# Linear-attention block and ternary feed-forward, each with residual and layer norm

A Trainium2 kernel in Tile, and a series of changes to it. Each change is traced through the code, then its result is given.

The kernel loops over 16 sequences in three stages: `stage_a` projects and exponentiates queries and keys, `stage_b` forms the attention output and first layer norm, and `stage_c` runs the ternary feed-forward and second layer norm. Most matmul operands are held as a high and a low F32R tile, made by `split`, so that two or three matmul terms recover the precision. TensorE writes PSUM through four tags of two one-bank slots, while VectorE and ScalarE evacuate it and, with GpSimd, split and normalise. SBUF comes from the pools `const`, `act` and `small`, where tiles of one tag share a fixed number of slots and weight staging borrows tags that the stages use later. Tracked reads and writes generate the semaphores, and a tile takes a slot only once all accesses to that slot's earlier tile are done.

## The reference

~~~python
import numpy as np
import jax
import jax.numpy as jnp
def _softmax(x, axis=-1):
    return jax.nn.softmax(x, axis=axis)
def _gelu(x):
    return jax.nn.gelu(x, approximate=True)
def _silu(x):
    return jax.nn.silu(x)
def _sigmoid(x):
    return jax.nn.sigmoid(x)
def _layernorm(x, axis=-1, eps=1e-05):
    m = jnp.mean(x, axis=axis, keepdims=True)
    v = jnp.var(x, axis=axis, keepdims=True)
    return (x - m) / jnp.sqrt(v + eps)
def _scatter_add(tgt, idx, src, axis=0):
    return tgt.at[idx].add(src)
def _segment_sum(src, seg, n):
    return jax.ops.segment_sum(src, seg, n)
kernel_name = 'mk_seq_postln_d1_jaxref_r4_168f1f'
def setup_inputs(seed: int=0):
    np.random.seed(seed)
    _w = jnp.asarray
    def _L0_attn_setup():
        import jax, jax.numpy as jnp
        import numpy as np
        EMBED_DIM = 256
        NUM_HEADS = 16
        HEAD_DIM = EMBED_DIM // NUM_HEADS
        def _kernel_exp(x):
            return jnp.exp(x - jnp.max(x, axis=-1, keepdims=True))
        key = jax.random.key(seed)
        ks = jax.random.split(key, 9)
        s = 1.0 / np.sqrt(EMBED_DIM)
        inp = {'x': jax.random.normal(ks[0], (4, 2048, EMBED_DIM), dtype=jnp.float32)}
        for i, name in enumerate(['q', 'k', 'v', 'o']):
            inp[f'W{name}'] = jax.random.uniform(ks[1 + 2 * i], (EMBED_DIM, EMBED_DIM), jnp.float32, -s, s)
            inp[f'b{name}'] = jax.random.uniform(ks[2 + 2 * i], (EMBED_DIM,), jnp.float32, -s, s)
        return inp
    _L0_attn_in = _L0_attn_setup()
    def _L0_ffn_setup():
        import jax, jax.numpy as jnp
        import numpy as np
        EPS = 1e-05
        def _quantize(W):
            gamma = jnp.mean(jnp.abs(W))
            return jnp.clip(jnp.round(W / (gamma + EPS)), -1.0, 1.0)
        key = jax.random.key(seed)
        k_x, k_w1, k_b1, k_w2, k_b2 = jax.random.split(key, 5)
        n_embd = 256
        d_ff = 4 * n_embd
        B, S = (4, 1024)
        bound1 = 1.0 / np.sqrt(n_embd)
        bound2 = 1.0 / np.sqrt(d_ff)
        x = jax.random.normal(k_x, (B, S, n_embd), dtype=jnp.float32)
        W1 = jax.random.uniform(k_w1, (d_ff, n_embd), jnp.float32, -bound1, bound1)
        b1 = jax.random.uniform(k_b1, (d_ff,), jnp.float32, -bound1, bound1)
        W2 = jax.random.uniform(k_w2, (n_embd, d_ff), jnp.float32, -bound2, bound2)
        b2 = jax.random.uniform(k_b2, (n_embd,), jnp.float32, -bound2, bound2)
        return {'x': x, 'W1': W1, 'b1': b1, 'W2': W2, 'b2': b2}
    _L0_ffn_in = _L0_ffn_setup()
    _d = {'L0_attn_x': _L0_attn_in['x'], 'L0_attn_Wq': _L0_attn_in['Wq'], 'L0_attn_bq': _L0_attn_in['bq'], 'L0_attn_Wk': _L0_attn_in['Wk'], 'L0_attn_bk': _L0_attn_in['bk'], 'L0_attn_Wv': _L0_attn_in['Wv'], 'L0_attn_bv': _L0_attn_in['bv'], 'L0_attn_Wo': _L0_attn_in['Wo'], 'L0_attn_bo': _L0_attn_in['bo'], 'L0_ffn_W1': _L0_ffn_in['W1'], 'L0_ffn_b1': _L0_ffn_in['b1'], 'L0_ffn_W2': _L0_ffn_in['W2'], 'L0_ffn_b2': _L0_ffn_in['b2']}
    _x0 = _d['L0_attn_x']
    _d['L0_attn_x'] = jax.random.normal(jax.random.fold_in(jax.random.key(seed), 1), (16, 512, 256), dtype=_x0.dtype)
    del _x0
    return _d
def reference(L0_attn_x, L0_attn_Wq, L0_attn_bq, L0_attn_Wk, L0_attn_bk, L0_attn_Wv, L0_attn_bv, L0_attn_Wo, L0_attn_bo, L0_ffn_W1, L0_ffn_b1, L0_ffn_W2, L0_ffn_b2):
    def _L0_attn_ref(x, Wq, bq, Wk, bk, Wv, bv, Wo, bo):
        import jax, jax.numpy as jnp
        import numpy as np
        EMBED_DIM = 256
        NUM_HEADS = 16
        HEAD_DIM = EMBED_DIM // NUM_HEADS
        def _kernel_exp(x):
            return jnp.exp(x - jnp.max(x, axis=-1, keepdims=True))
        b, s, e = x.shape
        def proj(W, bias):
            return (x @ W.T + bias).reshape(b, s, NUM_HEADS, HEAD_DIM).transpose(0, 2, 1, 3)
        q = proj(Wq, bq)
        k = proj(Wk, bk)
        v = proj(Wv, bv)
        q_kern = _kernel_exp(q)
        k_kern = _kernel_exp(k)
        kv = jnp.einsum('bhsd,bhse->bhde', k_kern, v)
        k_sum = jnp.sum(k_kern, axis=2)
        denom = jnp.einsum('bhqd,bhd->bhq', q_kern, k_sum) + 1e-06
        y = jnp.einsum('bhqd,bhde->bhqe', q_kern, kv) / denom[..., None]
        y = y.transpose(0, 2, 1, 3).reshape(b, s, e)
        return y @ Wo.T + bo
    def _L0_ffn_ref(x, W1, b1, W2, b2):
        import jax, jax.numpy as jnp
        import numpy as np
        EPS = 1e-05
        def _quantize(W):
            gamma = jnp.mean(jnp.abs(W))
            return jnp.clip(jnp.round(W / (gamma + EPS)), -1.0, 1.0)
        Wq1 = _quantize(W1)
        Wq2 = _quantize(W2)
        h = jax.nn.relu(jnp.einsum('bsd,fd->bsf', x, Wq1) + b1)
        out = jnp.einsum('bsf,df->bsd', h, Wq2) + b2
        return out
    x = L0_attn_x
    x = _layernorm(x + _L0_attn_ref(x, L0_attn_Wq, L0_attn_bq, L0_attn_Wk, L0_attn_bk, L0_attn_Wv, L0_attn_bv, L0_attn_Wo, L0_attn_bo), axis=-1)
    x = _layernorm(x + _L0_ffn_ref(x, L0_ffn_W1, L0_ffn_b1, L0_ffn_W2, L0_ffn_b2), axis=-1)
    return x
_drawn_inputs = setup_inputs
def setup_inputs(seed=0):
    import zlib
    import numpy as np
    out = dict(_drawn_inputs(seed))
    spreads = {}
    factors = {'L0_attn_Wq': 8.0,
     'L0_attn_bq': 24.817,
     'L0_attn_Wk': 8.0,
     'L0_attn_bk': 23.091,
     'L0_attn_Wv': 3.863,
     'L0_attn_bv': 2.863,
     'L0_ffn_b1': 21.866,
     'L0_ffn_b2': 64.0}
    for name, (base, spread) in spreads.items():
        noise = np.random.default_rng([zlib.crc32(name.encode()), seed]).standard_normal(out[name].shape)
        drawn = base * np.exp(spread * noise) if base else spread * noise
        out[name] = jnp.asarray(drawn.astype(out[name].dtype))
    for name, factor in factors.items():
        out[name] = (out[name] * factor).astype(out[name].dtype)
    return out
~~~

## The kernel

This version passes the check below.

~~~python
from contextlib import ExitStack
import concourse.bass as bass
import concourse.tile as tile
from concourse import mybir
from concourse.masks import make_block_diagonal, make_identity
from concourse._compat import with_exitstack
F32 = mybir.dt.float32
F32R = mybir.dt.float32r
AF = mybir.ActivationFunctionType
ALU = mybir.AluOpType
AX = mybir.AxisListType
P = 128
HD = 16
LN_EPS = 1e-5
Q_EPS = 1e-5
DEN_EPS = 1e-6
@with_exitstack
def block_kernel(ctx: ExitStack, tc: tile.TileContext, x, xT, wqT, wkT, wvT, woT,
                 bq, bk, bv, bo, w1T, b1, w2T, b2, out):
    nc = tc.nc
    NB, S, E = x.shape
    FF = w1T.shape[1]
    T = S // P
    EC = E // P
    FC = FF // P
    NH = E // HD
    HB = 10
    const = ctx.enter_context(tc.tile_pool(name="const", bufs=1))
    act = ctx.enter_context(tc.tile_pool(name="act", bufs=1))
    small = ctx.enter_context(tc.tile_pool(name="small", bufs=3))
    psum = ctx.enter_context(tc.tile_pool(name="psum", bufs=2, space=bass.MemoryType.PSUM))
    def as32(t):
        return t.bitcast(F32)
    def split(hi, lo, src, copy, sub):
        copy(hi, src)
        sub.tensor_tensor(lo, src, as32(hi), ALU.subtract)
    def dual(shape, tag, name, bufs=1, pool=None):
        kw = {} if pool else {"bufs": bufs}
        pool = pool or act
        return tuple(
            pool.tile(shape, F32R, tag=f"{tag}{s}", name=f"{name}{s}", **kw) for s in ("h", "l")
        )
    TERMS = ((0, 0), (0, 1), (1, 0))
    xts = {}
    def load(b):
        xt32 = act.tile([P, EC, S], F32, tag="xt32", name=f"xt32_{b}")
        nc.sync.dma_start(out=xt32, in_=xT[b])
        x32 = act.tile([P, T, E], F32, tag="x32", name=f"x32_{b}", bufs=3)
        nc.sync.dma_start(out=x32, in_=x[b].rearrange("(p t) e -> p t e", p=P))
        xts[b] = (xt32, x32)
    ident = const.tile([P, P], F32, tag="ident", name="ident")
    make_identity(nc, ident)
    w32 = act.tile([P, EC, 2 * E], F32, tag="x1Th", name="w32qk")
    for j, w in enumerate((wqT, wkT)):
        nc.scalar.dma_start(
            out=w32[:, :, j * E:(j + 1) * E], in_=w.rearrange("(c p) o -> p c o", p=P)
        )
    load(0)
    bqk = const.tile([P, 2 * E], F32, tag="bqk", name="bqk")
    for j, bias in enumerate((bq, bk)):
        nc.scalar.dma_start(out=bqk[:, j * E:(j + 1) * E], in_=bias.partition_broadcast(P))
    wqk = dual([P, EC, 2 * E], "wqk", "wqk", pool=const)
    split(wqk[0], wqk[1], w32, nc.vector.tensor_copy, nc.vector)
    load(1)
    wv32 = act.tile([P, EC, E], F32, tag="gh", name="w32v")
    nc.scalar.dma_start(out=wv32, in_=wvT.rearrange("(c p) o -> p c o", p=P))
    wo32 = act.tile([P, EC, E], F32, tag="gl", name="w32o")
    nc.scalar.dma_start(out=wo32, in_=woT.rearrange("(c p) o -> p c o", p=P))
    bv_col = const.tile([P, EC], F32, tag="bv_col", name="bv_col")
    nc.scalar.dma_start(out=bv_col, in_=bv)
    bo_bc = const.tile([P, E], F32, tag="bo_bc", name="bo_bc")
    nc.scalar.dma_start(out=bo_bc, in_=bo.partition_broadcast(P))
    b1_sb = const.tile([P, FC], F32, tag="b1_sb", name="b1_sb")
    nc.scalar.dma_start(out=b1_sb, in_=b1)
    b2_bc = const.tile([P, E], F32, tag="b2_bc", name="b2_bc")
    nc.scalar.dma_start(out=b2_bc, in_=b2.partition_broadcast(P))
    QC = EC * FF // 4
    w1v = w1T.rearrange("(c p) (h f) -> c h p f", p=P, f=QC)
    w2v = w2T.rearrange("(q c p) o -> q p c o", p=P, q=4)
    pieces = ([], [])
    for q in range(4):
        w = act.tile([P, QC], F32, tag="hh", name=f"w1_32_{q}", bufs=HB)
        nc.sync.dma_start(out=w, in_=w1v[q // 2, q % 2])
        pieces[0].append(w)
    for q in range(4):
        w = act.tile([P, QC], F32, tag="hl", name=f"w2_32_{q}", bufs=HB)
        nc.sync.dma_start(out=w.rearrange("p (c o) -> p c o", o=E), in_=w2v[q])
        pieces[1].append(w)
    ones = const.tile([P, P], F32, tag="ones", name="ones")
    nc.vector.memset(ones, 1.0)
    expo = const.tile([P, T], F32, tag="expo", name="expo")
    nc.vector.memset(expo, -0.5)
    mask = const.tile([P, P], F32, tag="mask", name="mask")
    make_block_diagonal(nc, mask, HD)
    bvmask = const.tile([P, EC, P], F32, tag="bvmask", name="bvmask")
    w1 = const.tile([P, EC, FF], F32R, tag="w1", name="w1")
    w2 = const.tile([P, FC, E], F32R, tag="w2", name="w2")
    def prepare():
        for c in range(EC):
            nc.vector.tensor_scalar(bvmask[:, c, :], mask, bv_col[:, c:c + 1], None, ALU.mult)
        wv = dual([P, EC, E], "wv", "wv", pool=const)
        split(wv[0], wv[1], wv32, nc.vector.tensor_copy, nc.vector)
        wo = dual([P, EC, E], "wo", "wo", pool=const)
        split(wo[0], wo[1], wo32, nc.vector.tensor_copy, nc.vector)
        return wv, wo
    def quantize():
        sums = const.tile([P, 2, 4], F32, tag="sums", name="sums")
        for j in range(2):
            for q in range(4):
                nc.vector.tensor_reduce(
                    sums[:, j, q:q + 1], pieces[j][q], AX.X, ALU.add, apply_absolute_value=True
                )
        sum2 = const.tile([P, 2], F32, tag="sum2", name="sum2")
        nc.vector.tensor_reduce(sum2, sums, AX.X, ALU.add)
        tot = psum.tile([P, 512], F32, tag="mm", name="tot")
        nc.tensor.matmul(tot[:, 0:2], ones, sum2, start=True, stop=True)
        half = const.tile([P, 2], F32, tag="half", name="half")
        nc.vector.tensor_scalar(half, tot[:, 0:2], 0.5 / (E * FF), 0.5 * Q_EPS, ALU.mult, ALU.add)
        nhalf = const.tile([P, 2], F32, tag="nhalf", name="nhalf")
        nc.vector.tensor_scalar(nhalf, half, -1.0, None, ALU.mult)
        for j, w in enumerate((w1, w2)):
            flat = w.rearrange("p c f -> p (c f)")
            for q in range(4):
                neg = act.tile([P, QC], F32, tag="h32", name=f"neg_{j}_{q}", bufs=3)
                nc.vector.tensor_scalar(neg, pieces[j][q], nhalf[:, j:j + 1], None, ALU.is_lt)
                nc.vector.scalar_tensor_tensor(
                    out=flat[:, q * QC:(q + 1) * QC], in0=pieces[j][q], scalar=half[:, j:j + 1],
                    in1=neg, op0=ALU.is_gt, op1=ALU.subtract,
                )
    def transposed(src, tag, name):
        hi, lo = dual([P, EC, S], tag, name)
        for c in range(EC):
            pt = psum.tile([P, S], F32, tag="tr", name=f"{name}p{c}")
            for t in range(T):
                nc.tensor.transpose(pt[:, t * P:(t + 1) * P], src[:, t, c * P:(c + 1) * P], ident)
            split(hi[:, c, :], lo[:, c, :], pt, nc.scalar.copy, nc.vector)
        return hi, lo
    def layernorm(dst, r, name):
        stats = small.tile([P, T, 6], F32, tag="stats", name=f"st_{name}")
        mv = small.tile([P, T, 2], F32, tag="mv", name=f"mv_{name}")
        for t in range(T):
            nc.vector.bn_stats(stats[:, t, :], r[:, t, :])
            nc.vector.bn_aggr(mv[:, t, :], stats[:, t, :])
        ve = small.tile([P, T], F32, tag="ve", name=f"ve_{name}")
        nc.vector.tensor_scalar(ve, mv[:, :, 1], LN_EPS, None, ALU.add)
        rstd = small.tile([P, T], F32, tag="rstd", name=f"rs_{name}")
        nc.gpsimd.tensor_tensor(rstd, ve, expo, ALU.pow)
        nmr = small.tile([P, T], F32, tag="nmr", name=f"nm_{name}")
        nc.vector.scalar_tensor_tensor(
            out=nmr, in0=mv[:, :, 0], scalar=-1.0, in1=rstd, op0=ALU.mult, op1=ALU.mult
        )
        for t in range(T):
            nc.scalar.activation(
                dst[:, t, :], r[:, t, :], AF.Identity,
                bias=nmr[:, t:t + 1], scale=rstd[:, t:t + 1],
            )
    wv = wo = None
    st = {}
    def stage_a(b):
        xt32, x32 = xts.pop(b)
        xt = dual([P, EC, S], "xt", f"xt_{b}", bufs=2)
        split(xt[0], xt[1], xt32, nc.scalar.copy, nc.gpsimd)
        ex = act.tile([P, T, 2 * E], F32, tag="ex", name=f"ex_{b}")
        for t in range(T):
            tok = slice(t * P, (t + 1) * P)
            pqk = psum.tile([P, 512], F32, tag="qk", name=f"pqk_{b}_{t}")
            n = 0
            for c in range(EC):
                for i, j in TERMS:
                    nc.tensor.matmul(pqk, xt[i][:, c, tok], wqk[j][:, c, :],
                                     start=(n == 0), stop=(n == 3 * EC - 1))
                    n += 1
            qk = act.tile([P, 2 * NH, HD], F32, tag="qk", name=f"qk_{b}_{t}", bufs=3)
            flat = qk.rearrange("p g d -> p (g d)")
            nc.vector.tensor_tensor(flat, pqk, bqk, ALU.add)
            mx = small.tile([P, 2 * NH], F32, tag="mx", name=f"mx_{b}_{t}")
            nc.vector.tensor_reduce(mx, qk, AX.X, ALU.max)
            nc.gpsimd.tensor_tensor(
                qk, qk, mx.unsqueeze(2).to_broadcast([P, 2 * NH, HD]), ALU.subtract
            )
            nc.scalar.activation(ex[:, t, :], flat, AF.Exp)
        xs = dual([P, T, E], "xs", f"xs_{b}")
        split(xs[0], xs[1], x32, nc.scalar.copy, nc.gpsimd)
        xb = x32
        nc.gpsimd.tensor_tensor(
            xb, x32, bo_bc.unsqueeze(1).to_broadcast([P, T, E]), ALU.add
        )
        exk = dual([P, T, E], "exk", f"exk_{b}")
        split(exk[0], exk[1], ex[:, :, E:2 * E], nc.vector.tensor_copy, nc.vector)
        ks2 = act.tile([P, 2, E], F32, tag="ks2", name=f"ks2_{b}")
        nc.gpsimd.tensor_tensor(ks2, ex[:, 0:2, E:2 * E], ex[:, 2:4, E:2 * E], ALU.add)
        ks1 = act.tile([P, E], F32, tag="ks1", name=f"ks1_{b}")
        nc.gpsimd.tensor_tensor(ks1, ks2[:, 0, :], ks2[:, 1, :], ALU.add)
        st[b] = (xs, xb, ex, exk, ks1)
    def stage_b(b):
        xs, xb, ex, exk, ks1 = st.pop(b)
        pks = psum.tile([P, 512], F32, tag="mm", name=f"pks_{b}")
        nc.tensor.matmul(pks[:, 0:E], ones, ks1, start=True, stop=True)
        pg = psum.tile([P, EC, E], F32, tag="mm", name=f"pg_{b}")
        for c in range(EC):
            n = 0
            for t in range(T):
                for i, j in TERMS:
                    nc.tensor.matmul(pg[:, c, :], xs[i][:, t, c * P:(c + 1) * P], exk[j][:, t, :],
                                     start=(n == 0), stop=(n == 3 * T - 1))
                    n += 1
        g = dual([P, EC, E], "g", f"g_{b}")
        split(g[0], g[1], pg, nc.scalar.copy, nc.vector)
        qs = act.tile([P, T, E], F32, tag="qs", name=f"qs_{b}")
        nc.vector.tensor_tensor(
            qs, ex[:, :, 0:E], pks[:, 0:E].unsqueeze(1).to_broadcast([P, T, E]), ALU.mult
        )
        kvb = act.tile([P, EC, P], F32, tag="kvb", name=f"kvb_{b}")
        nc.vector.tensor_tensor(
            kvb, pks[:, 0:E].rearrange("p (c e) -> p c e", c=EC), bvmask, ALU.mult
        )
        den = small.tile([P, T * NH], F32, tag="den", name=f"den_{b}")
        nc.vector.tensor_reduce(
            den, qs.rearrange("p t (h d) -> p (t h) d", d=HD), AX.X, ALU.add
        )
        nc.vector.tensor_scalar(den, den, DEN_EPS, None, ALU.add)
        rden = small.tile([P, T * NH], F32, tag="rden", name=f"rden_{b}")
        nc.vector.reciprocal(rden, den)
        nc.gpsimd.tensor_tensor(
            qs.rearrange("p t (h d) -> p t h d", d=HD),
            ex[:, :, 0:E].rearrange("p t (h d) -> p t h d", d=HD),
            rden.rearrange("p (t h) -> p t h", t=T).unsqueeze(3).to_broadcast([P, T, NH, HD]),
            ALU.mult,
        )
        pkv = psum.tile([P, 512], F32, tag="mm", name=f"pkv_{b}")
        for c in range(EC):
            n = 0
            for ec in range(EC):
                for i, j in TERMS:
                    nc.tensor.matmul(
                        pkv[:, c * P:(c + 1) * P], wv[i][:, ec, c * P:(c + 1) * P],
                        g[j][:, ec, c * P:(c + 1) * P],
                        start=(n == 0), stop=(n == 3 * EC - 1))
                    n += 1
        kvm = act.tile([P, EC, P], F32, tag="kvm", name=f"kvm_{b}")
        nc.vector.tensor_tensor(
            kvm, pkv[:, 0:EC * P].rearrange("p (c e) -> p c e", c=EC),
            mask.unsqueeze(1).to_broadcast([P, EC, P]), ALU.mult,
        )
        nc.gpsimd.tensor_tensor(kvm, kvm, kvb, ALU.add)
        kv = dual([P, EC, P], "kv", f"kv_{b}")
        split(kv[0], kv[1], kvm, nc.scalar.copy, nc.gpsimd)
        pm = psum.tile([P, EC, E], F32, tag="mm", name=f"pm_{b}")
        for c in range(EC):
            for n, (i, j) in enumerate(TERMS):
                nc.tensor.matmul(pm[:, c, :], kv[i][:, c, :], wo[j][:, c, :],
                                 start=(n == 0), stop=(n == 2))
        m = dual([P, EC, E], "m", f"m_{b}")
        split(m[0], m[1], pm, nc.scalar.copy, nc.vector)
        qT = transposed(qs, "qT", f"qT_{b}")
        r = act.tile([P, T, E], F32, tag="r", name=f"r_{b}", bufs=3)
        for h in range(T // 2):
            pa = psum.tile([P, 2, E], F32, tag="mm", name=f"pa_{b}_{h}")
            for k in range(2):
                t = 2 * h + k
                n = 0
                for c in range(EC):
                    for i, j in TERMS:
                        nc.tensor.matmul(pa[:, k, :], qT[i][:, c, t * P:(t + 1) * P], m[j][:, c, :],
                                         start=(n == 0), stop=(n == 3 * EC - 1))
                        n += 1
            nc.vector.tensor_tensor(r[:, 2 * h:2 * h + 2, :], pa, xb[:, 2 * h:2 * h + 2, :], ALU.add)
        x1 = r
        layernorm(x1, r, f"a{b}")
        x1b = act.tile([P, T, E], F32, tag="x1b", name=f"x1b_{b}", bufs=2)
        nc.gpsimd.tensor_tensor(
            x1b, x1, b2_bc.unsqueeze(1).to_broadcast([P, T, E]), ALU.add
        )
        st[b] = (x1, x1b)
    def stage_c(b):
        x1, x1b = st.pop(b)
        x1T = transposed(x1, "x1T", f"x1T_{b}")
        hs = []
        for f in range(FC):
            ph = psum.tile([P, S], F32, tag="h", name=f"ph_{b}_{f}")
            n = 0
            for i in range(2):
                for c in range(EC):
                    nc.tensor.matmul(ph, w1[:, c, f * P:(f + 1) * P], x1T[i][:, c, :],
                                     start=(n == 0), stop=(n == 2 * EC - 1))
                    n += 1
            h32 = act.tile([P, S], F32, tag="h32", name=f"h32_{b}_{f}", bufs=3)
            hh = act.tile([P, S], F32R, tag="hh", name=f"hh_{b}_{f}", bufs=HB)
            hl = act.tile([P, S], F32R, tag="hl", name=f"hl_{b}_{f}", bufs=HB)
            nc.scalar.activation(hh, ph, AF.Relu, bias=b1_sb[:, f:f + 1])
            nc.scalar.activation(h32, ph, AF.Relu, bias=b1_sb[:, f:f + 1])
            nc.vector.tensor_tensor(hl, h32, as32(hh), ALU.subtract)
            hs.append((hh, hl))
        r = act.tile([P, T, E], F32, tag="r", name=f"r2_{b}", bufs=3)
        for h in range(T // 2):
            pf = psum.tile([P, 2, E], F32, tag="mm", name=f"pf_{b}_{h}")
            for k in range(2):
                t = 2 * h + k
                n = 0
                for f in range(FC):
                    for hx in hs[f]:
                        nc.tensor.matmul(pf[:, k, :], hx[:, t * P:(t + 1) * P], w2[:, f, :],
                                         start=(n == 0), stop=(n == 2 * FC - 1))
                        n += 1
            nc.vector.tensor_tensor(r[:, 2 * h:2 * h + 2, :], pf, x1b[:, 2 * h:2 * h + 2, :], ALU.add)
        o = r
        layernorm(o, r, f"f{b}")
        nc.sync.dma_start(out=out[b].rearrange("(p t) e -> p t e", p=P), in_=o)
    for i in range(NB + 1):
        if 1 <= i and i + 1 < NB:
            load(i + 1)
        if i < NB:
            stage_a(i)
        if i == 0:
            wv, wo = prepare()
            quantize()
        if i < NB:
            stage_b(i)
        if 0 <= i - 1:
            stage_c(i - 1)
def kernel(L0_attn_x, L0_attn_Wq, L0_attn_bq, L0_attn_Wk, L0_attn_bk, L0_attn_Wv, L0_attn_bv,
           L0_attn_Wo, L0_attn_bo, L0_ffn_W1, L0_ffn_b1, L0_ffn_W2, L0_ffn_b2):
    import numpy as np
    import concourse.bacc as bacc
    from concourse.bass_utils import run_bass_kernel_spmd
    def laid(a):
        return np.ascontiguousarray(a)
    def turned(a):
        return np.ascontiguousarray(np.asarray(a).T)
    xa = np.asarray(L0_attn_x)
    nb, s, e = xa.shape
    xt = xa.reshape(nb, P, s // P, e // P, P).transpose(0, 4, 3, 2, 1)
    ins = {
        "x": laid(L0_attn_x),
        "xT": laid(xt.reshape(nb, P, e // P, s)),
        "wqT": turned(L0_attn_Wq),
        "wkT": turned(L0_attn_Wk),
        "wvT": turned(L0_attn_Wv),
        "woT": turned(L0_attn_Wo),
        "bq": laid(L0_attn_bq),
        "bk": laid(L0_attn_bk),
        "bv": turned(np.asarray(L0_attn_bv).reshape(-1, P)),
        "bo": laid(L0_attn_bo),
        "w1T": turned(L0_ffn_W1),
        "b1": turned(np.asarray(L0_ffn_b1).reshape(-1, P)),
        "w2T": turned(L0_ffn_W2),
        "b2": laid(L0_ffn_b2),
    }
    nc = bacc.Bacc("TRN2", target_bir_lowering=False, num_devices=1)
    arrays, args = {}, []
    for name, a in ins.items():
        arrays[f"in_{name}_dram"] = a
        args.append(nc.dram_tensor(f"in_{name}_dram", a.shape, mybir.dt.from_np(a.dtype), kind="ExternalInput").ap())
    args.append(nc.dram_tensor("out_0_dram", ins["x"].shape, F32, kind="ExternalOutput").ap())
    with tile.TileContext(nc) as tc:
        block_kernel(tc, *args)
    r = run_bass_kernel_spmd(nc, [arrays], core_ids=[0])
    return r.results[0]["out_0_dram"]
~~~

## The check

Each version is built for the chip and then run in the instruction-level simulator with its race detector on. The run must end, and the outputs must be finite and agree with the reference within bounds. A version can fail by a data race (a PSUM bank conflict among them), a semaphore race, a deadlock, NaN or inf, wrong values, a read of memory that it has not written, or a refusal by the build. The simulator fills memory that was never written with NaN and refuses most reads of bytes that still belong to an earlier tile. Tile gives a tile its slot at its first write; tiles of one tag take their slots in the order in which the code first writes them, while other ready work may be reordered; a deadlock over slots is found when the kernel is built.

## Change 1, to the kernel above

~~~diff
--- before.py
+++ after.py
@@ -24,7 +24,7 @@
     EC = E // P
     FC = FF // P
     NH = E // HD
-    HB = 10
+    HB = 11
     const = ctx.enter_context(tc.tile_pool(name="const", bufs=1))
     act = ctx.enter_context(tc.tile_pool(name="act", bufs=1))
     small = ctx.enter_context(tc.tile_pool(name="small", bufs=3))
@@ -306,18 +306,18 @@
         o = r
         layernorm(o, r, f"f{b}")
         nc.sync.dma_start(out=out[b].rearrange("(p t) e -> p t e", p=P), in_=o)
-    for i in range(NB + 1):
+    for i in range(NB + 2):
         if 1 <= i and i + 1 < NB:
             load(i + 1)
+        if 0 <= i - 2:
+            stage_c(i - 2)
+        if 0 <= i - 1 < NB:
+            stage_b(i - 1)
         if i < NB:
             stage_a(i)
         if i == 0:
             wv, wo = prepare()
             quantize()
-        if i < NB:
-            stage_b(i)
-        if 0 <= i - 1:
-            stage_c(i - 1)
 def kernel(L0_attn_x, L0_attn_Wq, L0_attn_bq, L0_attn_Wk, L0_attn_bk, L0_attn_Wv, L0_attn_bv,
            L0_attn_Wo, L0_attn_bo, L0_ffn_W1, L0_ffn_b1, L0_ffn_W2, L0_ffn_b2):
     import numpy as np
~~~

The change raises HB from 10 to 11 and reorders the main loop so that each pass runs stage_c(i - 2), stage_b(i - 1) and then stage_a(i), with one more pass. Two things are to be checked: whether all the pools fit in SBUF with the added hh and hl slots, and whether the single-slot tiles kept in st are last read by stage_b before the next stage_a writes their tags.

Per partition, `const` takes 38.7 KiB: 8 each for `w1`, `w2` and the `wqk` pair, 4 each for the `wv` and `wo` pairs, and 6.7 for the rest. In `act`, an `hh` or `hl` slot is 512 four-byte elements, 2 KiB, so `HB = 11` makes the two tags 44 KiB. The other `act` tags take 123 KiB: 16 for `xt`, 12 each for `x32` and `r`, 48 for `ex`, `xs`, `exk`, `x1T`, `qT` and `x1b`, and 35 for the rest. `small` needs three times 864 bytes, 2592 bytes.

The sum is 208.25 KiB. The Trainium skill's page "SBUF — State Buffer" leaves 224 less 16, about 208 KiB usable. `const` and `act` at 167 leave under 2.3 KiB, so `small` does not fit.

`stage_b(i - 1)` reads `xs`, `ex`, `exk` and `ks1` in code before `stage_a(i)` writes those tags, so the second place holds. The build has no room for `small`.

Verdict: the build refuses it.

Result: the version was refused by the build.

~~~text
ValueError: Not enough space for pool "small" with 2.53125 kb per partition, max_allocated=0 in MemoryType.SB. There was 2.125 kb per partition left
  Pool allocated at kernel.py:30
  line 356, in kernel: block_kernel(tc, *args)
~~~

## Change 2, to the kernel above

~~~diff
--- before.py
+++ after.py
@@ -181,7 +181,7 @@
             nc.scalar.activation(ex[:, t, :], flat, AF.Exp)
         xs = dual([P, T, E], "xs", f"xs_{b}")
         split(xs[0], xs[1], x32, nc.scalar.copy, nc.gpsimd)
-        xb = x32
+        xb = act.tile([P, T, E], F32, tag="xb", name=f"xb_{b}")
         nc.gpsimd.tensor_tensor(
             xb, x32, bo_bc.unsqueeze(1).to_broadcast([P, T, E]), ALU.add
         )
@@ -253,7 +253,7 @@
         m = dual([P, EC, E], "m", f"m_{b}")
         split(m[0], m[1], pm, nc.scalar.copy, nc.vector)
         qT = transposed(qs, "qT", f"qT_{b}")
-        r = act.tile([P, T, E], F32, tag="r", name=f"r_{b}", bufs=3)
+        r = act.tile([P, T, E], F32, tag="r", name=f"r_{b}")
         for h in range(T // 2):
             pa = psum.tile([P, 2, E], F32, tag="mm", name=f"pa_{b}_{h}")
             for k in range(2):
~~~

The change gives xb its own tile under the tag xb instead of reusing x32 in place, and drops bufs=3 from the tile r in stage_b. Two things are to be checked: whether stage_b(b) has finished reading xb before stage_a(b + 1) writes that slot, and whether the tag r has enough slots while x1 waits for stage_c.

`xb_b` is written by one `nc.gpsimd.tensor_tensor` in `stage_a(b)`. Its last reader is the add of `pa` and `xb[:, 2 * h:2 * h + 2, :]` in `stage_b(b)` at `h = 1`. Both stand in pass `b` of the loop, and `stage_a(b + 1)` stands in pass `b + 1`. With the one slot of tag `xb`, the GpSimd write of `xb_{b+1}` waits for that VectorE add, so the first place holds.

The pool `act` is opened with `bufs=1`, so a `tile()` call in it without `bufs` asks for one slot. The call `r = act.tile([P, T, E], F32, tag="r", name=f"r_{b}")` in `stage_b` now does so. `stage_c` uses the same tag in the same pool with `name=f"r2_{b}", bufs=3`.

Tiles of one tag share one set of slots, which has one size. Pass 0 sets tag `r` to one slot in `stage_b(0)`, and pass 1 repeats it in `stage_b(1)`. The same pass then calls `stage_c(0)`, which asks for three slots of `r`. The two requests contradict each other, and the build stops at that `tile()` call.

Verdict: the build refuses it.

Result: the version was refused by the build.

~~~text
AssertionError: In a pool, same tags must have the same bufs, align_bytes and offset, but bufs 3 != 1 or align_bytes 32 != 32 or offset None != None for r
  line 356, in kernel: block_kernel(tc, *args)
  line 320, in block_kernel: stage_c(i - 1)
  line 294, in stage_c: r = act.tile([P, T, E], F32, tag="r", name=f"r2_{b}", bufs=3)
~~~

## Change 3, to the kernel above

~~~diff
--- before.py
+++ after.py
@@ -306,18 +306,18 @@
         o = r
         layernorm(o, r, f"f{b}")
         nc.sync.dma_start(out=out[b].rearrange("(p t) e -> p t e", p=P), in_=o)
-    for i in range(NB + 1):
+    for i in range(NB + 2):
         if 1 <= i and i + 1 < NB:
             load(i + 1)
+        if 0 <= i - 2:
+            stage_c(i - 2)
+        if 0 <= i - 1 < NB:
+            stage_b(i - 1)
         if i < NB:
             stage_a(i)
         if i == 0:
             wv, wo = prepare()
             quantize()
-        if i < NB:
-            stage_b(i)
-        if 0 <= i - 1:
-            stage_c(i - 1)
 def kernel(L0_attn_x, L0_attn_Wq, L0_attn_bq, L0_attn_Wk, L0_attn_bk, L0_attn_Wv, L0_attn_bv,
            L0_attn_Wo, L0_attn_bo, L0_ffn_W1, L0_ffn_b1, L0_ffn_W2, L0_ffn_b2):
     import numpy as np
~~~

The change reorders the main loop so that each pass runs stage_c(i - 2), stage_b(i - 1) and then stage_a(i), with one more pass. Two things are to be checked: whether the three x32 slots cover each xb until stage_b reads it with load(i + 1) issued first, and whether the single slots of xs, ex, exk and ks1 are released before stage_a(i) writes them.

In pass `i`, `load(i + 1)` is the fourth user of `x32` after batches `i - 2`, `i - 1` and `i`, so it takes the slot of `x32_{i-2}`. The last reader of that slot is the add into `r` in `stage_b(i - 2)`, which stands in pass `i - 1`. The three live tiles are then `xb_{i-1}`, `x32_i` and `x32_{i+1}`, which fills `bufs=3` exactly. The one `xt32` slot passes to batch `i + 1` once the `split` in `stage_a(i)` has read it. Besides the loaded `xt32_i`, that `split` needs only a slot of each `xt` tag, whose two slots were last read in `stage_a(i - 2)` and `stage_a(i - 1)`, so no circle forms.

`xs`, `ex`, `exk` and `ks1` of batch `i - 1` are read only in `stage_a(i - 1)` and `stage_b(i - 1)`. Pass `i` writes `stage_b(i - 1)` before `stage_a(i)`, so each new first write waits only for earlier code.

`range(NB + 2)` ends at `i = 17`, which runs `stage_c(15)`. All 16 batches pass through the three stages in order.

Verdict: it passes the check.

Result: the version passed the check.

## Change 4, to the kernel above

~~~diff
--- before.py
+++ after.py
@@ -50,7 +50,7 @@
         xts[b] = (xt32, x32)
     ident = const.tile([P, P], F32, tag="ident", name="ident")
     make_identity(nc, ident)
-    w32 = act.tile([P, EC, 2 * E], F32, tag="x1Th", name="w32qk")
+    w32 = act.tile([P, EC, 2 * E], F32, tag="w32qk", name="w32qk", bufs=1)
     for j, w in enumerate((wqT, wkT)):
         nc.scalar.dma_start(
             out=w32[:, :, j * E:(j + 1) * E], in_=w.rearrange("(c p) o -> p c o", p=P)
@@ -62,9 +62,9 @@
     wqk = dual([P, EC, 2 * E], "wqk", "wqk", pool=const)
     split(wqk[0], wqk[1], w32, nc.vector.tensor_copy, nc.vector)
     load(1)
-    wv32 = act.tile([P, EC, E], F32, tag="gh", name="w32v")
+    wv32 = act.tile([P, EC, E], F32, tag="w32v", name="w32v", bufs=1)
     nc.scalar.dma_start(out=wv32, in_=wvT.rearrange("(c p) o -> p c o", p=P))
-    wo32 = act.tile([P, EC, E], F32, tag="gl", name="w32o")
+    wo32 = act.tile([P, EC, E], F32, tag="w32o", name="w32o", bufs=1)
     nc.scalar.dma_start(out=wo32, in_=woT.rearrange("(c p) o -> p c o", p=P))
     bv_col = const.tile([P, EC], F32, tag="bv_col", name="bv_col")
     nc.scalar.dma_start(out=bv_col, in_=bv)
~~~

The change moves the weight staging tiles w32, wv32 and wo32 from the tags x1Th, gh and gl to three tags of their own with one slot each. Two things are to be checked: whether the splits into wqk, wv and wo still read their staging tiles only after the loads land, and whether the pools fit in SBUF with the three added tags.

`w32` is filled by two `nc.scalar.dma_start` calls, one per half, and `split(wqk[0], wqk[1], w32, ...)` reads both halves. `wv32` and `wo32` are filled by one DMA each and read by the two splits in `prepare()`. Each read depends on the writes to its own tile, whatever the tag, so VectorE waits for the loads and the first place holds.

A tag keeps its slots as long as its pool is open. `x1Th` is still 4 KiB for `transposed(x1, "x1T", ...)`, and `gh` and `gl` are still 2 KiB each for `g`, so nothing is given back. The new tags add 4 KiB for [P, 2, 512] and 2 KiB twice for [P, 2, 256], 8 KiB on top of the 163 KiB that `act` takes in the version it starts from.

`const` takes 38.7 KiB, so the two pools need 209.7 KiB per partition. The Trainium skill's page "SBUF — State Buffer" gives about 208 KiB usable, so `act` does not fit after `const`, before `small` is counted.

Verdict: the build refuses it.

Result: the version was refused by the build.

~~~text
ValueError: Not enough space for pool "act" with 171 kb per partition, max_allocated=0 in MemoryType.SB. There was 169.125 kb per partition left
  Pool allocated at kernel.py:29
  line 356, in kernel: block_kernel(tc, *args)
~~~
